# RWKV time mixing and top-two mixture-of-experts block with adaptive layer norm

A Trainium2 kernel in raw Bass, and a series of changes to it. Each change is traced through the code, then its result is given.

The first phase walks the 4096 tokens in eight chunks of 512: the vector engine normalises and runs the RWKV recurrence as scans, the scalar engine supplies the exponentials and the modulation, and the tensor engine does the projections, transposes and ranking matmuls. Every second chunk `route` picks two experts per token, and the GPSIMD queue scatters the rows from `hrow` into per-expert regions of `rows_d`. The second phase runs `NT` = 72 row tiles through a skewed pipeline of gate/up, SiLU, transpose, down and weighing, with `X` and `yy` in rings of `RING` slots and `xT`, `sg`, `hh` and `hhT` in pairs. Hand-offs between engines are counting semaphores, whose thresholds mostly follow the chunk, pair or tile number. At the end both choices of each token are reloaded, summed, gated and added to the residual.

## The inputs

The reference program's inputs, by name, type and shape:

~~~text
L0_attn_x: float32 [16, 256, 128]
L0_attn_time_decay: float32 [1, 1, 128]
L0_attn_time_first: float32 [1, 1, 128]
L0_attn_time_mix_k: float32 [1, 1, 128]
L0_attn_time_mix_v: float32 [1, 1, 128]
L0_attn_time_mix_r: float32 [1, 1, 128]
L0_attn_Wk: float32 [128, 128]
L0_attn_Wv: float32 [128, 128]
L0_attn_Wr: float32 [128, 128]
L0_attn_Wo: float32 [128, 128]
L0_ffn_gate_w: float32 [8, 128]
L0_ffn_w1: float32 [8, 512, 128]
L0_ffn_w2: float32 [8, 128, 512]
L0_ffn_w3: float32 [8, 512, 128]
L0_c: float32 [16, 128]
L0_wmod: float32 [128, 768]
~~~

## The kernel

This version passes the check below.

~~~python
from contextlib import ExitStack
import concourse.bass as bass
from concourse import mybir
F32 = mybir.dt.float32
BF16 = mybir.dt.bfloat16
I32 = mybir.dt.int32
U32 = mybir.dt.uint32
ALU = mybir.AluOpType
ACT = mybir.ActivationFunctionType
AX_X = mybir.AxisListType.X
P = 128
B, T, C = 16, 256, 128
TOKENS = B * T
E, F = 8, 512
FB = F // P
CHUNK = 512
SEQS = CHUNK // T
TILES = CHUNK // P
NCH = TOKENS // CHUNK
PAIRT = 2 * TILES
REGION = TOKENS + P
DUMMY = E * REGION
ROW = C + 2
NT = 72
RING = 8
PAIR_DMAS = 16 * 2 * TILES
NEG = -1e38
DROP = -3e38
NOWHERE = 1 << 20
EPS = 1e-5
JITTER2 = 0.02
assert (2 * TOKENS + E * (P - 1)) // P <= NT and NT % RING == 0
def bc(ap, axis, n):
    u = ap.unsqueeze(axis)
    shape = list(u.shape)
    shape[axis] = n
    return u.to_broadcast(shape)
def block_program(nc, x_d, par_d, wproj_d, gatew_d, w1_d, w3_d, w2_d, cT_d, wmod_d, out_d):
    with ExitStack() as ctx:
        def sb(name, shape, dt=F32):
            return ctx.enter_context(nc.sbuf_tensor(name, shape, dt))
        sems = {}
        def S(name):
            if name not in sems:
                sems[name] = ctx.enter_context(nc.semaphore(name))
            return sems[name]
        rows_d = nc.dram_tensor("expert_rows", [DUMMY + P, ROW], F32, kind="Internal").ap()
        y_d = nc.dram_tensor("choice_rows", [2 * TOKENS, C], F32, kind="Internal").ap()
        gates_d = nc.dram_tensor("gate_scratch", [B, 2 * C], F32, kind="Internal").ap()
        bank = [ctx.enter_context(nc.psum_tensor(f"bank{i}", [P, 512], F32)) for i in range(8)]
        pK, pV, pR, pXn, pXn2, pBack, pAttn, pSmall = bank
        pGate, pUp, pHt, pXt, pY = bank[0:2], bank[2:4], bank[4:6], bank[6], bank[7]
        pLogit = pSmall[:, 0:TILES * E]
        pRank = pSmall[:, 64:64 + PAIRT * E]
        pCount = pSmall[:, 192:192 + E]
        ident = sb("ident", [P, P])
        before = sb("before", [P, P], BF16)
        ones = sb("ones", [P, P], BF16)
        ones8 = sb("ones8", [P, E])
        eps = sb("eps", [P, 1])
        par = sb("par", [P, 5])
        wproj = sb("wproj", [P, 4, C])
        wnow = sb("wnow", [P, 3, C])
        wprev = sb("wprev", [P, 3, C])
        gatew = sb("gatew", [P, E])
        w1 = sb("w1", [P, E * F])
        w3 = sb("w3", [P, E * F])
        w2 = sb("w2", [P, E * F])
        cT = sb("cT", [P, B])
        cexp = sb("cexp", [P, B])
        cinv = sb("cinv", [P, B])
        csilu = sb("csilu", [P, B])
        wmod = sb("wmod", [P, 6 * C])
        mods = sb("mods", [P, 4, B])
        gsign = sb("gsign", [B, 2 * C])
        gabs = sb("gabs", [B, 2 * C])
        graw = sb("graw", [B, 2 * C])
        gone = sb("gone", [B, 2 * C])
        gfix = sb("gfix", [B, 2 * C])
        gates = sb("gates", [P, B, 2, C])
        wog = sb("wog", [P, B, C])
        edecay = sb("edecay", [P, 1])
        wdecay = sb("wdecay", [P, 1])
        prio = sb("prio", [P, E])
        ereg = sb("ereg", [P, E])
        eoff = sb("eoff", [P, E])
        thr = sb("thr", [P, TOKENS // P])
        pcol = sb("pcol", [P, 2])
        ids = sb("ids", [P, 2, TOKENS // P], I32)
        padrow = sb("padrow", [P, ROW])
        xs = sb("xs", [P, TOKENS // P, C])
        bn1 = sb("bn1", [P, TILES, 6])
        mv1 = sb("mv1", [P, TILES, 2])
        lnv1 = sb("lnv1", [P, TILES])
        rstd1 = sb("rstd1", [P, TILES])
        bn2 = sb("bn2", [P, TILES, 6])
        mv2 = sb("mv2", [P, TILES, 2])
        lnv2 = sb("lnv2", [P, TILES])
        rstd2 = sb("rstd2", [P, TILES])
        xn = sb("xn", [P, TILES, C])
        xn2 = sb("xn2", [P, TILES, C])
        hT = sb("hT", [P, SEQS, T + 1])
        h2T = sb("h2T", [P, CHUNK])
        pmax = sb("pmax", [P, SEQS, T + 1])
        z = sb("z", [P, CHUNK])
        arg = sb("arg", [P, 4, CHUNK])
        fac = sb("fac", [P, 4, CHUNK])
        fv = sb("fv", [P, CHUNK])
        ev = sb("ev", [P, CHUNK])
        sa_ = sb("state_a", [P, CHUNK + 1])
        sb_ = sb("state_b", [P, CHUNK + 1])
        num0 = sb("num0", [P, CHUNK])
        num = sb("num", [P, CHUNK])
        den0 = sb("den0", [P, CHUNK])
        den1 = sb("den1", [P, CHUNK])
        den = sb("den", [P, CHUNK])
        rabs = sb("rabs", [P, CHUNK])
        rexp = sb("rexp", [P, CHUNK])
        lden = sb("lden", [P, CHUNK])
        garg = sb("garg", [P, CHUNK])
        gfac = sb("gfac", [P, CHUNK])
        yT = sb("yT", [P, CHUNK])
        hrow = sb("hrow", [P, 2, 2, TILES, ROW])
        LL = sb("LL", [P, 2, PAIRT, E])
        top = sb("top", [P, 2, PAIRT])
        eq = sb("eq", [P, 2, PAIRT, E])
        pick = sb("pick", [P, 2, PAIRT, E])
        pbest = sb("pbest", [P, 2, PAIRT])
        hot = sb("hot", [P, 2, PAIRT, E])
        hots = sb("hots", [P, PAIRT, E], BF16)
        dif = sb("dif", [P, 2, PAIRT, E])
        mag = sb("mag", [P, 2, PAIRT, E])
        lim = sb("lim", [P, 2, PAIRT, E])
        keep = sb("keep", [P, 2, PAIRT, E])
        dexp = sb("dexp", [P, 2, PAIRT, E])
        kexp = sb("kexp", [P, 2, PAIRT, E])
        ksum = sb("ksum", [P, 2, PAIRT])
        base = sb("base", [P, E])
        pos = sb("pos", [P, PAIRT, E])
        hpos = sb("hpos", [P, 2, PAIRT, E])
        slot = sb("slot", [P, 2, PAIRT], I32)
        cnt = sb("cnt", [P, E])
        more = sb("more", [P, E, TOKENS // P])
        ntile = sb("ntile", [P, E])
        tend = sb("tend", [P, E])
        tstart = sb("tstart", [P, E])
        padidx = sb("padidx", [P, E], I32)
        started = sb("started", [P, E])
        ended = sb("ended", [P, E])
        inside = sb("inside", [P, E])
        rbase = sb("rbase", [P, E])
        rowv = sb("rowv", [P, E])
        prod = sb("prod", [P, 2, E])
        sums = sb("sums", [P, 2])
        plan = sb("plan", [P, 2])
        table = sb("table", [1, 2, NT], I32)
        X = [sb(f"X{i}", [P, ROW]) for i in range(RING)]
        xT = [sb(f"xT{i}", [P, P]) for i in range(2)]
        sg = [sb(f"sg{i}", [P, F]) for i in range(2)]
        hh = [sb(f"hh{i}", [P, F]) for i in range(2)]
        hhT = [sb(f"hhT{i}", [P, F]) for i in range(2)]
        yy = [sb(f"yy{i}", [P, C]) for i in range(RING)]
        ych = [w[:].rearrange("p (k c) -> p k c", c=C) for w in (w1, w3)]
        fsum = sb("fsum", [P, 2, TILES, C])
        fgat = sb("fgat", [P, 2, TILES, C])
        f1, e1, f2, e2 = (fac[:, i, :] for i in range(4))
        seq2 = lambda ap: ap.rearrange("p (s t) -> p s t", s=SEQS)
        til = lambda ap: ap.rearrange("p (k c) -> p k c", k=TILES)
        def settle(eng):
            eng.sem_inc(S(f"settled_{eng.engine.name}"), 1)
        block = ctx.enter_context(nc.Block())
        def front(eng, step):
            step(0, 0)
            with eng.Fori(0, (NCH - 2) // 2, 1) as i:
                step(i * 2 + 1, 1)
                step(i * 2 + 2, 0)
            step(NCH - 1, 1)
            step(NCH, 0)
        @block.sync
        def _(sp):
            xv = x_d.rearrange("b (h p) c -> p (b h) c", p=P)
            cut = 2 * TILES
            sp.dma_start(xs[:, 0:cut, :], xv[:, 0:cut, :]).then_inc(S("x_head"), 16)
            sp.dma_start(cT[:], cT_d).then_inc(S("cond_loaded"), 16)
            sp.dma_start(wmod[:], wmod_d).then_inc(S("cond_loaded"), 16)
            sp.dma_start(par[:], par_d).then_inc(S("par_loaded"), 16)
            sp.dma_start(wproj[:], wproj_d).then_inc(S("par_loaded"), 16)
            sp.dma_start(xs[:, cut:, :], xv[:, cut:, :]).then_inc(S("x_rest"), 16)
            sp.dma_start(gatew[:], gatew_d).then_inc(S("gatew_loaded"), 16)
            sp.wait_ge(S("gfix_ready"), 1)
            sp.dma_start(gates_d, gfix[:]).then_inc(S("gates_stored"), 16)
            sp.wait_ge(S("gates_stored"), 16)
            sp.dma_start(gates[:].rearrange("p b g c -> p (b g c)"),
                         gates_d.rearrange("b g -> (b g)").partition_broadcast(P)).then_inc(S("gates_loaded"), 16)
            sp.wait_ge(S("padrow_ready"), 2)
            sp.dma_start(rows_d[DUMMY:DUMMY + P, :], padrow[:]).then_inc(S("dummy_stored"), 16)
            sp.dma_start(w1[:], w1_d).then_inc(S("experts_loaded"), 16)
            sp.dma_start(w3[:], w3_d).then_inc(S("experts_loaded"), 16)
            sp.dma_start(w2[:], w2_d).then_inc(S("experts_loaded"), 16)
            sp.wait_ge(S("dummy_stored"), 16)
            sp.wait_ge(S("pads_landed"), 16 * E)
            sp.wait_ge(S("rows_landed0"), PAIR_DMAS * NCH // 2)
            sp.wait_ge(S("rows_landed1"), PAIR_DMAS * NCH // 2)
            sp.wait_ge(S("table_ready"), 1)
            def load_tile(j, b):
                row = sp.value_load(table[0:1, 0, bass.ds(j, 1)], min_val=0, max_val=DUMMY)
                sp.dma_start(X[b][:], rows_d[bass.ds(row, P), :]).then_inc(S(f"tile_loaded{b}"), 16)
            for b in range(RING):
                load_tile(b, b)
            with sp.Fori(1, NT // RING, 1) as i:
                for b in range(RING):
                    sp.wait_ge(S(f"y_landed{b}"), i * 16)
                    load_tile(i * RING + b, b)
            for b in range(RING):
                sp.wait_ge(S(f"y_landed{b}"), 16 * NT // RING)
            yv = y_d.rearrange("(g k p) c -> p g k c", g=2, p=P)
            for c in range(NCH):
                for g in range(2):
                    sp.dma_start(ych[g][:, c * TILES:(c + 1) * TILES, :],
                                 yv[:, g, c * TILES:(c + 1) * TILES, :]).then_inc(S(f"y_loaded{c}"), 16)
            ov = out_d.rearrange("b (h p) c -> p (b h) c", p=P)
            for c in range(NCH):
                sp.wait_ge(S("out_ready"), c + 1)
                sp.dma_start(ov[:, c * TILES:(c + 1) * TILES, :],
                             xs[:, c * TILES:(c + 1) * TILES, :]).then_inc(S("out_stored"), 16)
            sp.wait_ge(S("out_stored"), 16 * NCH)
        @block.gpsimd
        def _(pool):
            pool.memset(ident[:], 0.0).then_inc(S("blank"), 1)
            pool.memset(before[:], 1.0).then_inc(S("blank"), 1)
            pool.memset(ones[:], 1.0).then_inc(S("ones_ready"), 1)
            pool.wait_ge(S("blank"), 2)
            pool.affine_select(out=ident[:], in_=ident[:], compare_op=ALU.not_equal, fill=1.0, base=0,
                               pattern=[[-1, P]], channel_multiplier=1).then_inc(S("ident_ready"), 1)
            pool.affine_select(out=before[:], in_=before[:], compare_op=ALU.is_gt, fill=0.0, base=0,
                               pattern=[[1, P]], channel_multiplier=-1).then_inc(S("before_ready"), 1)
            fl = dict(allow_small_or_imprecise_dtypes=True)
            pool.iota(prio[:], [[-1, E]], base=E, channel_multiplier=0, **fl).then_inc(S("tables"), 1)
            pool.iota(ereg[:], [[REGION, E]], base=0, channel_multiplier=0, **fl).then_inc(S("tables"), 1)
            pool.iota(eoff[:], [[F, E]], base=0, channel_multiplier=0, **fl).then_inc(S("tables"), 1)
            pool.iota(base[:], [[REGION, E]], base=0, channel_multiplier=0, **fl).then_inc(S("tables"), 1)
            pool.iota(thr[:], [[P, TOKENS // P]], base=0, channel_multiplier=0, **fl).then_inc(S("tables"), 1)
            pool.iota(pcol[:, 0:1], [[0, 1]], base=0, channel_multiplier=1, **fl).then_inc(S("tables"), 1)
            pool.iota(pcol[:, 1:2], [[0, 1]], base=0, channel_multiplier=P, **fl).then_inc(S("tables"), 1)
            pool.iota(ids[:], [[TOKENS, 2], [P, TOKENS // P]], base=0, channel_multiplier=1).then_inc(S("ids_ready"), 1)
            pool.memset(padrow[:], 0.0).then_inc(S("padrow_ready"), 1)
            pool.wait_ge(S("padrow_ready"), 1)
            pool.iota(padrow[:, C:C + 1].bitcast(I32), [[0, 1]], base=NOWHERE, channel_multiplier=0)\
                .then_inc(S("padrow_ready"), 1)
            pool.wait_ge(S("gates_loaded"), 16)
            pool.wait_ge(S("par_loaded"), 32)
            pool.tensor_tensor(wog[:], bc(wproj[:, 3, :], 1, B), gates[:, :, 0, :], ALU.mult)\
                .then_inc(S("wog_ready"), 1)
            pool.wait_ge(S("ids_ready"), 1)
            def address(q):
                for h in range(2):
                    pool.tensor_copy(hrow[:, h, :, :, C].bitcast(I32),
                                     ids[:, :, bass.ds(q * PAIRT + h * TILES, TILES)]).then_inc(S(f"dest_ready{h}"), 1)
            def scatter(q):
                for h in range(2):
                    pool.wait_ge(S(f"dest_ready{h}"), q + 1)
                pool.wait_ge(S("slots_ready"), q + 1)
                pool.wait_ge(S("rows_ready"), q * 2 + 2)
                settle(pool)
                for h in range(2):
                    for k in range(TILES):
                        for g in range(2):
                            t = h * TILES + k
                            pool.indirect_dma_start(
                                rows_d, bass.IndirectOffsetOnAxis(ap=slot[:, g, t:t + 1].bitcast(U32), axis=0),
                                hrow[:, h, g, k, :], None).then_inc(S(f"rows_landed{h}"), 16)
            address(0)
            with pool.Fori(0, NCH // 2 - 1, 1) as q:
                scatter(q)
                for h in range(2):
                    pool.wait_ge(S(f"rows_landed{h}"), q * PAIR_DMAS + PAIR_DMAS)
                settle(pool)
                address(q + 1)
            scatter(NCH // 2 - 1)
            pool.wait_ge(S("pads_ready"), 1)
            for e in range(E):
                pool.indirect_dma_start(
                    rows_d, bass.IndirectOffsetOnAxis(ap=padidx[:, e:e + 1].bitcast(U32), axis=0),
                    padrow[:], None).then_inc(S("pads_landed"), 16)
            with pool.Fori(0, NT // RING, 1) as i:
                for b in range(RING):
                    pool.wait_ge(S("y_ready"), i * RING + (b + 1))
                    settle(pool)
                    pool.indirect_dma_start(
                        y_d, bass.IndirectOffsetOnAxis(ap=X[b][:, C:C + 1].bitcast(U32), axis=0), yy[b][:], None,
                        bounds_check=2 * TOKENS - 1, oob_is_err=False).then_inc(S(f"y_landed{b}"), 16)
        @block.tensor
        def _(pe):
            pe.wait_ge(S("cond_loaded"), 32)
            pe.wait_ge(S("csilu_ready"), 1)
            for n, j in enumerate((0, 1, 3, 4)):
                pe.matmul(pAttn[:, n * B:(n + 1) * B], wmod[:, j * C:(j + 1) * C], csilu[:], start=True, stop=True)
            for n, j in enumerate((2, 5)):
                m = pe.matmul(pBack[0:B, n * C:(n + 1) * C], csilu[:], wmod[:, j * C:(j + 1) * C],
                              start=True, stop=True)
            m.then_inc(S("mods_ready"), 1)
            pe.wait_ge(S("ident_ready"), 1)
            def turn1(c, first=False):
                pe.wait_ge(S("xn_ready"), c + 1)
                if not first:
                    pe.wait_ge(S("hT_ready"), c)
                for k in range(TILES):
                    m = pe.transpose(pXn[:, k * P:(k + 1) * P], xn[:, k, :], ident[:])
                m.then_inc(S("xnT_ready"), 1)
            def project(c, n, dst, done):
                pe.matmul(seq2(dst[:]), wnow[:, n, :], hT[:, :, 1:], start=True, stop=False)
                pe.matmul(seq2(dst[:]), wprev[:, n, :], hT[:, :, 0:T], start=False, stop=True).then_inc(S(done), 1)
            def proj_k(c, first=False):
                pe.wait_ge(S("hT_ready"), c + 1)
                if not first:
                    pe.wait_ge(S("z_ready"), c)
                project(c, 0, pK, "k_ready")
            def proj_v(c, first=False):
                if not first:
                    pe.wait_ge(S("vprods_ready"), c)
                project(c, 1, pV, "v_ready")
            def proj_r(c, first=False):
                if not first:
                    pe.wait_ge(S("garg_ready"), c)
                project(c, 2, pR, "r_ready")
            def step(c, parity):
                is0 = isinstance(c, int) and c == 0
                last = isinstance(c, int) and c >= NCH - 1
                ends = isinstance(c, int) and c == NCH
                if not last:
                    turn1(c + 1)
                if not is0:
                    pe.wait_ge(S("xn2_ready"), c)
                    for k in range(TILES):
                        m = pe.transpose(pXn2[:, k * P:(k + 1) * P], xn2[:, k, :], ident[:])
                    m.then_inc(S("xn2T_ready"), 1)
                if not last:
                    proj_k(c + 1)
                if not is0:
                    pe.wait_ge(S("h2T_ready"), c)
                    for k in range(TILES):
                        m = pe.matmul(pLogit[:, k * E:(k + 1) * E], h2T[:, k * P:(k + 1) * P], gatew[:],
                                      start=True, stop=True)
                    m.then_inc(S("logits_ready"), 1)
                    for k in range(TILES):
                        m = pe.transpose(pBack[:, k * P:(k + 1) * P], h2T[:, k * P:(k + 1) * P], ident[:])
                    m.then_inc(S("back_ready"), 1)
                if not last:
                    proj_v(c + 1)
                    proj_r(c + 1)
                if not ends:
                    pe.wait_ge(S("yT_ready"), c + 1)
                    for k in range(TILES):
                        m = pe.matmul(pAttn[:, k * P:(k + 1) * P], yT[:, k * P:(k + 1) * P],
                                      wog[:, bass.ds(c * SEQS + k // (TILES // SEQS), 1), :],
                                      start=True, stop=True)
                    m.then_inc(S("attn_ready"), 1)
                if parity == 0 and not is0:
                    q1 = c // 2 if isinstance(c, int) else step.pairs + 1
                    pe.wait_ge(S("hots_ready"), q1)
                    hv = hots[:].rearrange("p t e -> p (t e)")
                    pe.matmul(pRank, before[:], hv, start=True, stop=False)
                    for d in range(1, PAIRT):
                        m = pe.matmul(pRank[:, d * E:], ones[:], hv[:, 0:(PAIRT - d) * E],
                                      start=False, stop=d == PAIRT - 1)
                    for t in range(PAIRT):
                        m = pe.matmul(pCount, ones[:], hots[:, t, :], start=t == 0, stop=t == PAIRT - 1)
                    m.then_inc(S("ranks_ready"), 1)
            pe.wait_ge(S("proj_ready"), 1)
            turn1(0, first=True)
            proj_k(0, first=True)
            proj_v(0, first=True)
            proj_r(0, first=True)
            pe.wait_ge(S("gatew_loaded"), 16)
            pe.wait_ge(S("wog_ready"), 1)
            pe.wait_ge(S("before_ready"), 1)
            pe.wait_ge(S("ones_ready"), 1)
            step(0, 0)
            with pe.Fori(0, (NCH - 2) // 2, 1) as i:
                step.pairs = i
                step(i * 2 + 1, 1)
                step(i * 2 + 2, 0)
            step(NCH - 1, 1)
            step(NCH, 0)
            pe.wait_ge(S("plan_ready"), 1)
            for n in range(2):
                m = pe.transpose(pSmall[0:1, 256 + n * NT:256 + (n + 1) * NT], plan[0:NT, n:n + 1], ident[0:NT, 0:NT])
            m.then_inc(S("planT_ready"), 1)
            pe.wait_ge(S("table_ready"), 1)
            pe.wait_ge(S("experts_loaded"), 48)
            def turn_x(j, b, u, first=False):
                pe.wait_ge(S(f"tile_loaded{b}"), u)
                if not first:
                    pe.wait_ge(S("xT_ready"), j)
                pe.transpose(pXt[:, 0:P], X[b][:, 0:C], ident[:]).then_inc(S("tile_turned"), 1)
            def gate_up(j, b, first=False):
                off = pe.value_load(table[0:1, 1, bass.ds(j, 1)], min_val=0, max_val=(E - 1) * F)
                pe.wait_ge(S("xT_ready"), j + 1)
                if not first:
                    pe.wait_ge(S("h_ready"), j - 1)
                pe.matmul(pGate[b % 2][:], xT[b % 2][:], w1[:, bass.ds(off, F)], start=True, stop=True)\
                    .then_inc(S("gate_ready"), 1)
                pe.matmul(pUp[b % 2][:], xT[b % 2][:], w3[:, bass.ds(off, F)], start=True, stop=True)\
                    .then_inc(S("up_ready"), 1)
            def turn_h(j, b, first=False):
                pe.wait_ge(S("h_ready"), j + 1)
                if not first:
                    pe.wait_ge(S("hT_done"), j - 1)
                for k in range(FB):
                    m = pe.transpose(pHt[b % 2][:, k * P:(k + 1) * P], hh[b % 2][:, k * P:(k + 1) * P], ident[:])
                m.then_inc(S("h_turned"), 1)
            def down(j, b, first=False):
                off = pe.value_load(table[0:1, 1, bass.ds(j, 1)], min_val=0, max_val=(E - 1) * F)
                pe.wait_ge(S("hT_done"), j + 1)
                if not first:
                    pe.wait_ge(S("y_ready"), j)
                for k in range(FB):
                    m = pe.matmul(pY[:, 0:C], hhT[b % 2][:, k * P:(k + 1) * P], w2[:, bass.ds(off + k * P, P)],
                                  start=k == 0, stop=k == FB - 1)
                m.then_inc(S("down_ready"), 1)
            def loads(j):
                return 16 * (j // RING + 1)
            def tile_step(s, b):
                flat = isinstance(s, int)
                if not flat or s < NT:
                    gate_up(s, b, first=flat and s < 2)
                if not flat or s + 1 < NT:
                    turn_x(s + 1, (b + 1) % RING, loads(s + 1) if flat else i * 16 + 32 + 16 * ((b + 1) // RING))
                if not flat or 0 <= s - 1 < NT:
                    turn_h(s - 1, (b - 1) % RING, first=flat and s < 3)
                if not flat or s >= 2:
                    down(s - 2, (b - 2) % RING, first=flat and s < 3)
            turn_x(0, 0, loads(0), first=True)
            for s in range(RING):
                tile_step(s, s)
            with pe.Fori(0, NT // RING - 2, 1) as i:
                for b in range(RING):
                    tile_step(i * RING + (RING + b), b)
            for s in range(NT - RING, NT + 2):
                tile_step(s, s % RING)
        @block.scalar
        def _(act):
            act.preload_act_table_set("natural_log_exp_and_others")
            act.wait_ge(S("cond_loaded"), 32)
            act.activation(cexp[:], cT[:], ACT.Exp, scale=-1.0).then_inc(S("cexp_ready"), 1)
            act.wait_ge(S("par_loaded"), 32)
            act.activation(edecay[:], par[:, 0:1], ACT.Exp).then_inc(S("edecay_ready"), 1)
            act.wait_ge(S("eps_ready"), 1)
            def inv_std(c, mv, lnv, rstd, moments, logged, ready):
                act.wait_ge(S(moments), c + 1)
                act.activation(lnv[:], mv[:, :, 1], ACT.Ln, bias=eps[:, 0:1]).then_inc(S(logged), 1)
                act.wait_ge(S(logged), c + 1)
                act.activation(rstd[:], lnv[:], ACT.Exp, scale=-0.5).then_inc(S(ready), 1)
            def std1(c):
                inv_std(c, mv1, lnv1, rstd1, "moments1_ready", "lnv1_ready", "rstd1_ready")
            def std2(c):
                inv_std(c, mv2, lnv2, rstd2, "moments2_ready", "lnv2_ready", "rstd2_ready")
            def modulate1(c, first=False):
                act.wait_ge(S("xnT_ready"), c + 1)
                if not first:
                    act.wait_ge(S("r_ready"), c)
                for s in range(SEQS):
                    m = act.activation(hT[:, s, 1:], pXn[:, s * T:(s + 1) * T], ACT.Identity,
                                       scale=mods[:, 1, bass.ds(c * SEQS + s, 1)],
                                       bias=mods[:, 0, bass.ds(c * SEQS + s, 1)])
                m.then_inc(S("hT_ready"), 1)
            def modulate2(c):
                act.wait_ge(S("xn2T_ready"), c + 1)
                for s in range(SEQS):
                    m = act.activation(h2T[:, s * T:(s + 1) * T], pXn2[:, s * T:(s + 1) * T], ACT.Identity,
                                       scale=mods[:, 3, bass.ds(c * SEQS + s, 1)],
                                       bias=mods[:, 2, bass.ds(c * SEQS + s, 1)])
                m.then_inc(S("h2T_ready"), 1)
            def step(c, parity):
                is0 = isinstance(c, int) and c == 0
                last = isinstance(c, int) and c >= NCH - 1
                ends = isinstance(c, int) and c == NCH
                if not last:
                    std1(c + 1)
                if not is0:
                    std2(c - 1)
                if not ends:
                    act.wait_ge(S("args_ready"), c * 2 + 1)
                    act.activation(fac[:, 0:2, :], arg[:, 0:2, :], ACT.Exp, scale=-1.0).then_inc(S("facs_ready"), 1)
                    act.wait_ge(S("args_ready"), c * 2 + 2)
                    act.activation(fac[:, 2:4, :], arg[:, 2:4, :], ACT.Exp).then_inc(S("facs_ready"), 1)
                    act.wait_ge(S("r_ready"), c + 1)
                    act.activation(rabs[:], pR[:], ACT.Abs).then_inc(S("rabs_ready"), 1)
                    act.wait_ge(S("rabs_ready"), c + 1)
                    act.activation(rexp[:], rabs[:], ACT.Exp, scale=-1.0).then_inc(S("rexp_ready"), 1)
                if not last:
                    modulate1(c + 1)
                if not is0:
                    modulate2(c - 1)
                if not ends:
                    act.wait_ge(S("den_ready"), c + 1)
                    act.activation(lden[:], den[:], ACT.Ln).then_inc(S("lden_ready"), 1)
                if not is0:
                    act.wait_ge(S("back_ready"), c)
                    half = (parity + 1) % 2
                    sent = (c - 1) // 2 if isinstance(c, int) else step.pairs
                    act.wait_ge(S(f"dest_ready{half}"), sent + 1)
                    for g in range(2):
                        m = act.activation(hrow[:, half, g, :, 0:C], til(pBack[:]), ACT.Copy)
                    m.then_inc(S("rows_ready"), 1)
                if not ends:
                    act.wait_ge(S("garg_ready"), c + 1)
                    act.activation(gfac[:], garg[:], ACT.Exp).then_inc(S("gfac_ready"), 1)
                if parity == 0 and not is0:
                    q1 = c // 2 if isinstance(c, int) else step.pairs + 1
                    act.wait_ge(S("dif_ready"), q1)
                    act.activation(dexp[:], dif[:], ACT.Exp).then_inc(S("dexp_ready"), 1)
            std1(0)
            act.wait_ge(S("mods_fixed"), 1)
            modulate1(0, first=True)
            step(0, 0)
            with act.Fori(0, (NCH - 2) // 2, 1) as i:
                step.pairs = i
                step(i * 2 + 1, 1)
                step(i * 2 + 2, 0)
            step(NCH - 1, 1)
            step(NCH, 0)
            act.preload_act_table(ACT.Silu)
            def take_x(j, b, first=False):
                act.wait_ge(S("tile_turned"), j + 1)
                if not first:
                    act.wait_ge(S("up_ready"), j - 1)
                act.activation(xT[b % 2][:], pXt[:, 0:P], ACT.Copy).then_inc(S("xT_ready"), 1)
            def silu(j, b, first=False):
                act.wait_ge(S("gate_ready"), j + 1)
                if not first:
                    act.wait_ge(S("h_ready"), j - 1)
                act.activation(sg[b % 2][:], pGate[b % 2][:], ACT.Silu).then_inc(S("silu_ready"), 1)
            def weigh(j, b):
                act.wait_ge(S("down_ready"), j + 1)
                act.activation(yy[b][:], pY[:, 0:C], ACT.Copy, scale=X[b][:, C + 1:C + 2]).then_inc(S("y_ready"), 1)
            def tile_step(s, b):
                flat = isinstance(s, int)
                if not flat or s < NT:
                    silu(s, b, first=flat and s < 2)
                if not flat or s + 1 < NT:
                    take_x(s + 1, (b + 1) % RING, first=flat and s < 1)
                if not flat or s >= 2:
                    weigh(s - 2, (b - 2) % RING)
            take_x(0, 0, first=True)
            for s in range(RING):
                tile_step(s, s)
            with act.Fori(0, NT // RING - 2, 1) as i:
                for b in range(RING):
                    tile_step(i * RING + (RING + b), b)
            for s in range(NT - RING, NT + 2):
                tile_step(s, s % RING)
        @block.vector
        def _(dve):
            dve.memset(eps[:], EPS).then_inc(S("eps_ready"), 1)
            dve.memset(hT[:, :, 0], 0.0)
            dve.memset(pmax[:, :, 0], NEG)
            dve.memset(sa_[:, 0:1], 0.0)
            dve.memset(sb_[:, 0:1], 0.0)
            dve.memset(ones8[:], 1.0).then_inc(S("edges_ready"), 1)
            dve.wait_ge(S("cexp_ready"), 1)
            dve.tensor_scalar_add(cinv[:], cexp[:], 1.0).then_inc(S("cond"), 1)
            dve.wait_ge(S("cond"), 1)
            dve.reciprocal(cinv[:], cinv[:]).then_inc(S("cond"), 1)
            dve.wait_ge(S("cond"), 2)
            dve.tensor_tensor(csilu[:], cT[:], cinv[:], ALU.mult).then_inc(S("csilu_ready"), 1)
            def stats(c, bn, mv, told, ready):
                for k in range(TILES):
                    m = dve.bn_stats(bn[:, k, :], xs[:, bass.ds(c * TILES + k, 1), :])
                m.then_inc(S(told), 1)
                dve.wait_ge(S(told), c + 1)
                settle(dve)
                for k in range(TILES):
                    m = dve.bn_aggr(mv[:, k, :], bn[:, k, :])
                m.then_inc(S(ready), 1)
            def stats1(c):
                stats(c, bn1, mv1, "stats1", "moments1_ready")
            def stats2(c):
                stats(c, bn2, mv2, "stats2", "moments2_ready")
            def norm(c, dst, mv, rstd, ready):
                for k in range(TILES):
                    m = dve.tensor_scalar(dst[:, k, :], xs[:, bass.ds(c * TILES + k, 1), :], mv[:, k, 0:1],
                                          rstd[:, k:k + 1], ALU.subtract, ALU.mult)
                m.then_inc(S(ready), 1)
            def norm1(c, first=False):
                dve.wait_ge(S("rstd1_ready"), c + 1)
                if not first:
                    dve.wait_ge(S("xnT_ready"), c)
                norm(c, xn, mv1, rstd1, "xn_ready")
            def norm2(c):
                dve.wait_ge(S("rstd2_ready"), c + 1)
                norm(c, xn2, mv2, rstd2, "xn2_ready")
            dve.wait_ge(S("x_head"), 16)
            stats1(0)
            norm1(0, first=True)
            dve.wait_ge(S("mods_ready"), 1)
            mp = pAttn[:, 0:4 * B].rearrange("p (m b) -> p m b", m=4)
            for m_, one in ((0, 0.0), (1, 1.0), (2, 0.0), (3, 1.0)):
                m = dve.tensor_scalar_add(mods[:, m_, :], mp[:, m_, :], one)
            m.then_inc(S("mods_fixed"), 1)
            gp = pBack[0:B, 0:2 * C]
            dve.tensor_scalar(gsign[:], gp, 0.0, 2.0, ALU.is_ge, ALU.mult).then_inc(S("gate_parts"), 1)
            dve.tensor_copy(graw[:], gp).then_inc(S("gate_parts"), 1)
            dve.wait_ge(S("gate_parts"), 2)
            dve.scalar_tensor_tensor(gabs[:], graw[:], -1.0, graw[:], ALU.mult, ALU.max).then_inc(S("gate_parts"), 1)
            dve.tensor_scalar_add(gone[:], gsign[:], -1.0).then_inc(S("gate_parts"), 1)
            dve.wait_ge(S("gate_parts"), 4)
            dve.scalar_tensor_tensor(gfix[:], gabs[:], 0.25, gone[:], ALU.max, ALU.mult).then_inc(S("gfix_ready"), 1)
            dve.wait_ge(S("par_loaded"), 32)
            for n in range(3):
                m = dve.tensor_scalar(wnow[:, n, :], wproj[:, n, :], par[:, 2 + n:3 + n], None, ALU.mult)
            m.then_inc(S("wnow_ready"), 1)
            dve.wait_ge(S("edecay_ready"), 1)
            dve.tensor_scalar(wdecay[:], edecay[:], -1.0, None, ALU.mult).then_inc(S("wdecay_ready"), 1)
            dve.wait_ge(S("wnow_ready"), 1)
            dve.tensor_tensor(wprev[:], wproj[:, 0:3, :], wnow[:], ALU.subtract).then_inc(S("proj_ready"), 1)
            dve.wait_ge(S("edges_ready"), 1)
            dve.wait_ge(S("wdecay_ready"), 1)
            dve.wait_ge(S("tables"), 7)
            def decay_args(c):
                dve.wait_ge(S("k_ready"), c + 1)
                for s in range(SEQS):
                    m = dve.tensor_tensor_scan(pmax[:, s, 1:], wdecay[:, 0:1].to_broadcast([P, T]),
                                               pK[:, s * T:(s + 1) * T], NEG, ALU.add, ALU.max)
                m.then_inc(S("pmax_ready"), 1)
                dve.wait_ge(S("pmax_ready"), c + 1)
                dve.tensor_tensor(seq2(z[:]), seq2(pK[:]), pmax[:, :, 0:T], ALU.subtract).then_inc(S("z_ready"), 1)
                dve.wait_ge(S("z_ready"), c + 1)
                dve.tensor_scalar(arg[:, 0, :], z[:], edecay[:, 0:1], 0.0, ALU.add, ALU.max)
                dve.tensor_scalar(arg[:, 1, :], z[:], par[:, 1:2], 0.0, ALU.add, ALU.max).then_inc(S("args_ready"), 1)
                dve.tensor_scalar(arg[:, 2, :], z[:], edecay[:, 0:1], 0.0, ALU.add, ALU.min)
                dve.tensor_scalar(arg[:, 3, :], z[:], par[:, 1:2], 0.0, ALU.add, ALU.min).then_inc(S("args_ready"), 1)
            def recur(c):
                dve.wait_ge(S("facs_ready"), c * 2 + 2)
                dve.wait_ge(S("v_ready"), c + 1)
                dve.tensor_tensor(fv[:], f2, pV[:], ALU.mult).then_inc(S("fv_ready"), 1)
                dve.tensor_tensor_scan(sb_[:, 1:], f1, f2, 0.0, ALU.mult, ALU.add).then_inc(S("b_ready"), 1)
                dve.wait_ge(S("fv_ready"), c + 1)
                dve.tensor_tensor_scan(sa_[:, 1:], f1, fv[:], 0.0, ALU.mult, ALU.add).then_inc(S("a_ready"), 1)
                dve.tensor_tensor(ev[:], e2, pV[:], ALU.mult).then_inc(S("vprods_ready"), 1)
                dve.wait_ge(S("b_ready"), c + 1)
                dve.tensor_tensor(den0[:], e1, sb_[:, 0:CHUNK], ALU.mult).then_inc(S("den0_ready"), 1)
                dve.wait_ge(S("a_ready"), c + 1)
                dve.tensor_tensor(num0[:], e1, sa_[:, 0:CHUNK], ALU.mult).then_inc(S("num0_ready"), 1)
                dve.wait_ge(S("den0_ready"), c + 1)
                dve.tensor_tensor(den1[:], den0[:], e2, ALU.add).then_inc(S("den1_ready"), 1)
                dve.wait_ge(S("num0_ready"), c + 1)
                dve.wait_ge(S("vprods_ready"), c + 1)
                dve.tensor_tensor(num[:], num0[:], ev[:], ALU.add).then_inc(S("num_ready"), 1)
                dve.wait_ge(S("den1_ready"), c + 1)
                dve.wait_ge(S("rexp_ready"), c + 1)
                dve.scalar_tensor_tensor(den[:], rexp[:], 1.0, den1[:], ALU.add, ALU.mult).then_inc(S("den_ready"), 1)
            ROUTE = 18
            def route(q, c1):
                n = [0]
                def link(m):
                    n[0] += 1
                    m.then_inc(S("route_step"), 1)
                    dve.wait_ge(S("route_step"), q * ROUTE + n[0])
                L1, L2 = LL[:, 0], LL[:, 1]
                def choose(g):
                    link(dve.tensor_reduce(top[:, g, :], LL[:, g], AX_X, ALU.max))
                    link(dve.tensor_tensor(eq[:, g], LL[:, g], bc(top[:, g, :], 2, E), ALU.is_equal))
                    link(dve.tensor_tensor(pick[:, g], eq[:, g], bc(prio[:], 1, PAIRT), ALU.mult))
                    link(dve.tensor_reduce(pbest[:, g, :], pick[:, g], AX_X, ALU.max))
                    link(dve.tensor_tensor(hot[:, g], pick[:, g], bc(pbest[:, g, :], 2, E), ALU.is_equal))
                choose(0)
                link(dve.scalar_tensor_tensor(L2, hot[:, 0], DROP, L1, ALU.mult, ALU.add))
                choose(1)
                dve.tensor_tensor(hots[:], hot[:, 0], hot[:, 1], ALU.add).then_inc(S("hots_ready"), 1)
                flat = lambda t: t[:].rearrange("p g t e -> p (g t) e")
                topb = bc(top[:].rearrange("p g t -> p (g t)"), 2, E)
                dve.tensor_tensor(flat(dif), flat(LL), topb, ALU.subtract).then_inc(S("dif_ready"), 1)
                link(dve.scalar_tensor_tensor(flat(mag), flat(LL), -1.0, flat(LL), ALU.mult, ALU.max))
                link(dve.tensor_tensor(flat(lim), flat(mag), topb, ALU.max))
                dve.wait_ge(S("dif_ready"), q + 1)
                link(dve.scalar_tensor_tensor(flat(keep), flat(lim), -JITTER2, flat(dif), ALU.mult, ALU.is_le))
                dve.wait_ge(S("dexp_ready"), q + 1)
                link(dve.tensor_tensor(kexp[:], keep[:], dexp[:], ALU.mult))
                link(dve.tensor_reduce(ksum[:], kexp[:], AX_X, ALU.add))
                for h in range(2):
                    dve.wait_ge(S(f"dest_ready{h}"), q + 1)
                for h in range(2):
                    dve.reciprocal(hrow[:, h, :, :, C + 1], ksum[:, :, h * TILES:(h + 1) * TILES])
                dve.wait_ge(S("ranks_ready"), q + 1)
                link(dve.tensor_tensor(pos[:], pRank.rearrange("p (t e) -> p t e", e=E), bc(base[:], 1, PAIRT),
                                       ALU.add))
                dve.tensor_tensor(base[:], base[:], pCount, ALU.add).then_inc(S("ranks_read"), 1)
                link(dve.tensor_tensor(hpos[:], hot[:], bc(pos[:], 1, 2), ALU.mult))
                with nc.allow_low_precision(reason="row numbers are whole and under 2**24"):
                    dve.tensor_reduce(slot[:], hpos[:], AX_X, ALU.add).then_inc(S("slots_ready"), 1)
                dve.wait_ge(S("ranks_read"), q + 1)
                assert n[0] == ROUTE
            def step(c, parity):
                is0 = isinstance(c, int) and c == 0
                last = isinstance(c, int) and c >= NCH - 1
                ends = isinstance(c, int) and c == NCH
                if not last:
                    stats1(c + 1)
                if not is0:
                    dve.wait_ge(S("attn_ready"), c)
                    xc = xs[:, bass.ds((c - 1) * TILES, TILES), :]
                    dve.tensor_tensor(xc, xc, til(pAttn[:]), ALU.add).then_inc(S("x1_ready"), 1)
                    dve.wait_ge(S("x1_ready"), c)
                    settle(dve)
                    stats2(c - 1)
                if not ends:
                    decay_args(c)
                if not last:
                    norm1(c + 1)
                if not is0:
                    norm2(c - 1)
                if not ends:
                    recur(c)
                    dve.wait_ge(S("lden_ready"), c + 1)
                    dve.scalar_tensor_tensor(garg[:], pR[:], 0.0, lden[:], ALU.min, ALU.subtract)\
                        .then_inc(S("garg_ready"), 1)
                if not is0:
                    half = (parity + 1) % 2
                    dve.wait_ge(S("logits_ready"), c)
                    dve.tensor_copy(LL[:, 0, half * TILES:(half + 1) * TILES, :],
                                    pLogit.rearrange("p (t e) -> p t e", e=E)).then_inc(S("logits_read"), 1)
                    dve.wait_ge(S("logits_read"), c)
                if not ends:
                    dve.wait_ge(S("gfac_ready"), c + 1)
                    if not is0:
                        dve.wait_ge(S("attn_ready"), c)
                    dve.tensor_tensor(yT[:], num[:], gfac[:], ALU.mult).then_inc(S("yT_ready"), 1)
                if parity == 0 and not is0:
                    route(c // 2 - 1 if isinstance(c, int) else step.pairs, c)
            step(0, 0)
            dve.wait_ge(S("x_rest"), 16)
            with dve.Fori(0, (NCH - 2) // 2, 1) as i:
                step.pairs = i
                step(i * 2 + 1, 1)
                step(i * 2 + 2, 0)
            step(NCH - 1, 1)
            step(NCH, 0)
            made = [0]
            def link(m):
                made[0] += 1
                m.then_inc(S("plan_step"), 1)
                dve.wait_ge(S("plan_step"), made[0])
            dve.tensor_scalar(padidx[:], base[:], pcol[:, 0:1], None, ALU.add).then_inc(S("pads_ready"), 1)
            link(dve.tensor_tensor(cnt[:], base[:], ereg[:], ALU.subtract))
            link(dve.tensor_tensor(more[:], bc(cnt[:], 2, TOKENS // P), bc(thr[:], 1, E), ALU.is_gt))
            link(dve.tensor_reduce(ntile[:], more[:], AX_X, ALU.add))
            link(dve.tensor_tensor_scan(tend[:], ones8[:], ntile[:], 0.0, ALU.mult, ALU.add))
            link(dve.tensor_tensor(tstart[:], tend[:], ntile[:], ALU.subtract))
            link(dve.tensor_scalar(started[:], tstart[:], pcol[:, 0:1], None, ALU.is_le))
            link(dve.tensor_scalar(ended[:], tend[:], pcol[:, 0:1], None, ALU.is_le))
            link(dve.tensor_tensor(inside[:], started[:], ended[:], ALU.subtract))
            link(dve.scalar_tensor_tensor(rbase[:], tstart[:], -float(P), ereg[:], ALU.mult, ALU.add))
            link(dve.tensor_scalar(rowv[:], rbase[:], pcol[:, 1:2], None, ALU.add))
            link(dve.tensor_tensor(prod[:, 0, :], inside[:], rowv[:], ALU.mult))
            link(dve.tensor_tensor(prod[:, 1, :], inside[:], eoff[:], ALU.mult))
            link(dve.tensor_reduce(sums[:], prod[:], AX_X, ALU.add))
            dve.tensor_copy(plan[:, 1:2], sums[:, 1:2])
            dve.scalar_tensor_tensor(plan[:, 0:1], ended[:, E - 1:E], float(DUMMY), sums[:, 0:1],
                                     ALU.mult, ALU.add).then_inc(S("plan_ready"), 1)
            dve.wait_ge(S("planT_ready"), 1)
            dve.tensor_copy(table[:].rearrange("p n t -> p (n t)"), pSmall[0:1, 256:256 + 2 * NT])\
                .then_inc(S("table_ready"), 1)
            def hidden(j, b, first=False):
                dve.wait_ge(S("silu_ready"), j + 1)
                dve.wait_ge(S("up_ready"), j + 1)
                if not first:
                    dve.wait_ge(S("h_turned"), j - 1)
                dve.tensor_tensor(hh[b % 2][:], sg[b % 2][:], pUp[b % 2][:], ALU.mult).then_inc(S("h_ready"), 1)
            def take_h(j, b, first=False):
                dve.wait_ge(S("h_turned"), j + 1)
                if not first:
                    dve.wait_ge(S("down_ready"), j - 1)
                dve.tensor_copy(hhT[b % 2][:], pHt[b % 2][:]).then_inc(S("hT_done"), 1)
            hidden(0, 0, first=True)
            for j in range(1, RING):
                hidden(j, j, first=j < 2)
                take_h(j - 1, j - 1, first=j < 3)
            with dve.Fori(0, NT // RING - 1, 1) as i:
                for u in range(RING):
                    hidden(i * RING + (RING + u), u)
                    take_h(i * RING + (RING + u - 1), (u + RING - 1) % RING)
            take_h(NT - 1, NT - 1)
            for c in range(NCH):
                ks = slice(c * TILES, (c + 1) * TILES)
                b = c % 2
                dve.wait_ge(S(f"y_loaded{c}"), 32)
                dve.tensor_tensor(fsum[:, b], ych[0][:, ks, :], ych[1][:, ks, :], ALU.add).then_inc(S("fsum"), 1)
                dve.wait_ge(S("fsum"), c + 1)
                gb = bc(gates[:, c * SEQS:(c + 1) * SEQS, 1, :], 2, TILES // SEQS)
                dve.tensor_tensor(fgat[:, b].rearrange("p (s k) c -> p s k c", s=SEQS),
                                  fsum[:, b].rearrange("p (s k) c -> p s k c", s=SEQS), gb, ALU.mult)\
                    .then_inc(S("fgat"), 1)
                dve.wait_ge(S("fgat"), c + 1)
                dve.tensor_tensor(xs[:, ks, :], xs[:, ks, :], fgat[:, b], ALU.add).then_inc(S("out_ready"), 1)
def kernel(L0_attn_x, L0_attn_time_decay, L0_attn_time_first, L0_attn_time_mix_k, L0_attn_time_mix_v,
           L0_attn_time_mix_r, L0_attn_Wk, L0_attn_Wv, L0_attn_Wr, L0_attn_Wo, L0_ffn_gate_w, L0_ffn_w1,
           L0_ffn_w2, L0_ffn_w3, L0_c, L0_wmod):
    import numpy as np
    import concourse.bacc as bacc
    from concourse.bass_utils import run_bass_kernel_spmd
    a = np.asarray
    arrays = {
        "x": a(L0_attn_x),
        "par": np.stack([a(v).reshape(-1) for v in (L0_attn_time_decay, L0_attn_time_first, L0_attn_time_mix_k,
                                                    L0_attn_time_mix_v, L0_attn_time_mix_r)], 1),
        "wproj": np.stack([a(w).T for w in (L0_attn_Wk, L0_attn_Wv, L0_attn_Wr, L0_attn_Wo)], 1),
        "gatew": a(L0_ffn_gate_w).T,
        "w1": a(L0_ffn_w1).transpose(2, 0, 1).reshape(P, E * F),
        "w3": a(L0_ffn_w3).transpose(2, 0, 1).reshape(P, E * F),
        "w2": a(L0_ffn_w2).reshape(E, C, FB, P).transpose(3, 0, 2, 1).reshape(P, E * F),
        "cT": a(L0_c).T,
        "wmod": a(L0_wmod),
    }
    arrays = {k: np.ascontiguousarray(v) for k, v in arrays.items()}
    nc = bacc.Bacc("TRN2", target_bir_lowering=False, num_devices=1)
    aps = [nc.dram_tensor("in_" + k, v.shape, mybir.dt.from_np(v.dtype), kind="ExternalInput").ap()
           for k, v in arrays.items()]
    out = nc.dram_tensor("out", (B, T, C), F32, kind="ExternalOutput").ap()
    block_program(nc, *aps, out)
    r = run_bass_kernel_spmd(nc, [{"in_" + k: v for k, v in arrays.items()}], core_ids=[0])
    return r.results[0]["out"]
~~~

## The check

Each version is built for the chip and then run in the instruction-level simulator with its race detector on. The run must end, and the outputs must be finite and agree with the reference within bounds. A version can fail by a data race (a PSUM bank conflict among them), a semaphore race, a deadlock, NaN or inf, wrong values, a read of memory that it has not written, or a refusal by the build. The simulator fills memory that was never written with NaN and refuses most reads of bytes that still belong to an earlier tile.

## Change 1, to the kernel above

~~~diff
--- before.py
+++ after.py
@@ -464,8 +464,10 @@
                                        scale=mods[:, 1, bass.ds(c * SEQS + s, 1)],
                                        bias=mods[:, 0, bass.ds(c * SEQS + s, 1)])
                 m.then_inc(S("hT_ready"), 1)
-            def modulate2(c):
+            def modulate2(c, first=False):
                 act.wait_ge(S("xn2T_ready"), c + 1)
+                if not first:
+                    act.wait_ge(S("back_ready"), c)
                 for s in range(SEQS):
                     m = act.activation(h2T[:, s * T:(s + 1) * T], pXn2[:, s * T:(s + 1) * T], ACT.Identity,
                                        scale=mods[:, 3, bass.ds(c * SEQS + s, 1)],
@@ -491,7 +493,7 @@
                 if not last:
                     modulate1(c + 1)
                 if not is0:
-                    modulate2(c - 1)
+                    modulate2(c - 1, first=isinstance(c, int) and c == 1)
                 if not ends:
                     act.wait_ge(S("den_ready"), c + 1)
                     act.activation(lden[:], den[:], ACT.Ln).then_inc(S("lden_ready"), 1)
@@ -499,7 +501,7 @@
                     act.wait_ge(S("back_ready"), c)
                     half = (parity + 1) % 2
                     sent = (c - 1) // 2 if isinstance(c, int) else step.pairs
-                    act.wait_ge(S(f"dest_ready{half}"), sent + 1)
+                    act.wait_ge(S(f"rows_landed{half}"), sent * (16 * 2 * TILES))
                     for g in range(2):
                         m = act.activation(hrow[:, half, g, :, 0:C], til(pBack[:]), ACT.Copy)
                     m.then_inc(S("rows_ready"), 1)
~~~

The change adds a `back_ready` wait to `modulate2` unless `first` is set, and makes the scalar engine wait on `rows_landed{half}` instead of `dest_ready{half}` before it writes `hrow`. Two things are to be checked: whether the `rows_landed{half}` count covers every scatter still reading that half of `hrow`, and whether the `back_ready` count in `modulate2` is reached before the tensor engine needs the new `h2T`.

`scatter(q)` issues `TILES` times 2 = 8 indirect DMAs per half, each adding 16 to `rows_landed{h}`, so 128 per pair. Before pair `sent` is written the wait asks for `sent * (16 * 2 * TILES)`, the whole count of pairs 0 to `sent` - 1. `scatter(sent)` needs the `rows_ready` that these very writes raise, so no later DMA fills the count; the Trainium skill's DMA page treats only a full count as landed data. `address` writes column `C` and the activation writes `0:C`, so the old `dest_ready` wait protected these bytes only through the `rows_landed` waits in front of `address(q + 1)`. The last scalar input of `scatter(sent - 1)` is `dexp_ready` at the end of step 2·`sent`, before the waiting step.

In step c, `modulate2(c - 1, ...)` waits for `back_ready` at c - 1. The tensor engine raises it on its last `h2T` transpose of step c - 1, and asks for `h2T_ready` at c only in step c. The scalar engine's own step c - 1 already waited for that count before copying `pBack`. In step 1 `c` is a loop expression, so `first` is false, and the wait is for 0.

Verdict: it passes the check.

Result: the version passed the check.

## Change 2, to the kernel above

~~~diff
--- before.py
+++ after.py
@@ -22,7 +22,7 @@
 DUMMY = E * REGION
 ROW = C + 2
 NT = 72
-RING = 8
+RING = 4
 PAIR_DMAS = 16 * 2 * TILES
 NEG = -1e38
 DROP = -3e38
@@ -773,13 +773,16 @@
                     dve.wait_ge(S("down_ready"), j - 1)
                 dve.tensor_copy(hhT[b % 2][:], pHt[b % 2][:]).then_inc(S("hT_done"), 1)
             hidden(0, 0, first=True)
-            for j in range(1, RING):
-                hidden(j, j, first=j < 2)
-                take_h(j - 1, j - 1, first=j < 3)
+            hidden(1, 1, first=True)
+            take_h(0, 0, first=True)
+            hidden(2, 2)
+            take_h(1, 1, first=True)
+            hidden(3, 3)
+            take_h(2, 2)
             with dve.Fori(0, NT // RING - 1, 1) as i:
                 for u in range(RING):
                     hidden(i * RING + (RING + u), u)
-                    take_h(i * RING + (RING + u - 1), (u + RING - 1) % RING)
+                    take_h(i * RING + (RING + u - 1), (u + 3) % RING)
             take_h(NT - 1, NT - 1)
             for c in range(NCH):
                 ks = slice(c * TILES, (c + 1) * TILES)
~~~

The change sets `RING` to 4 and writes out the vector engine's opening `hidden` and `take_h` calls by hand. Two things are to be checked: whether each `X[b]` and `yy[b]` is reused only after the `y_landed{b}` of its earlier tile, with no wait depending on later work, and whether the written-out calls and the `Fori` take every tile once with the right `first` flags.

Load j into slot `b` = j % 4 follows `sp.wait_ge(S(f"y_landed{b}"), i * 16)` with i = j // 4, so the scatter of tile j - 4 has added its full 16. That scatter, the last reader of `X[b]` and `yy[b]`, follows `y_ready` from `weigh(j - 4)`, which stands behind `down` and `turn_x` of the same tile. `weigh(j)` refills `yy[b]` only behind `down(j)`, which descends from `tile_loaded{b}` of tile j. `down(j - 4)` and `weigh(j - 4)` belong to step j - 2 of their engines and `turn_x(j)` to step j - 1, so each load depends only on earlier steps.

The written-out calls run `hidden` for tiles 0 to 3 and `take_h` for 0 to 2. The `Fori` makes 72 // 4 - 1 = 17 trips: `hidden` 4 to 71, `take_h` 3 to 70; `take_h(NT - 1, NT - 1)` adds 71. `(u + 3) % RING` has the parity of 4i + 3 + u, and the buffers go by `b % 2`. `first` marks tiles 0 and 1 in both functions, which have no tile two back.

Verdict: it passes the check.

Result: the version passed the check.

## Change 3, on top of change 2

~~~diff
--- before.py
+++ after.py
@@ -22,7 +22,7 @@
 DUMMY = E * REGION
 ROW = C + 2
 NT = 72
-RING = 4
+RING = 8
 PAIR_DMAS = 16 * 2 * TILES
 NEG = -1e38
 DROP = -3e38
~~~

The change sets `RING` back to 8 and leaves the vector engine's written-out opening calls and the `(u + 3) % RING` index as they are. Two things are to be checked: whether the `hhT` and `pHt` buffers that `(u + 3) % RING` selects match the tile `take_h` is given, and whether the opening calls and the `Fori` together run `hidden` and `take_h` for every tile.

`take_h` uses its index only as `b % 2`. In the `Fori` the tile is 8i + 7 + u, and `(u + 3) % RING` with `RING` 8 has the same parity as u + 7, so `hhT` and `pHt` match the tile.

The written-out calls stop at `hidden(3, 3)` and `take_h(2, 2)`. The `Fori` now starts at `hidden(i * RING + (RING + u), u)` with i = u = 0, which is tile 8, so `hidden` 4 to 7 and `take_h` 3 to 6 are never issued. `h_ready` stands at 4 when `hidden` for tile 8 waits for `silu_ready` at 9.

The tensor engine reaches step 5: `gate_up` passes with `h_ready` at 4, `turn_x(6)` passes, and `turn_h(4)` waits for `h_ready` at 5. `down(3)` comes after it, so `down_ready` stays at 3. The scalar engine does `silu(5)` and `take_x(6)`, then `weigh(3)` waits for `down_ready` at 4, with `silu_ready` at 6. The vector engine needs `silu(8)`, which is behind that `weigh`, and the next `h_ready` is behind the vector engine's wait: the circle is closed.

Verdict: it deadlocks.

Result: the version deadlocked.

~~~text
DeadlockException: Deadlock detected!
simulate(): machine quiescent with 6 timeline(s) still parked — deadlock:
  Core 0: PE waits for DVE, DVE waits for ACT, ACT waits for PE.
  The program has branches, so an instruction said to be still to come may never run.
  Core 0: PE is stuck at I-1167 (EventSemaphore, just before kernel.py:410): h_ready (Sem182) is 4 and must be >= 5. DVE I-3714 (TensorTensor, kernel.py:769) would add 1, but comes 2 instructions after I-3710, where DVE is stuck; 7 more instructions would add to it.
  Core 0: DVE is stuck at I-3710 (EventSemaphore, just before kernel.py:769): silu_ready (Sem205) is 6 and must be >= 9. ACT I-2860 (Activation, kernel.py:533) would add 1, but comes 2 instructions after I-2857, where ACT is stuck; 17 more instructions would add to it.
[cut]
~~~

## Change 4, on top of change 2

~~~diff
--- before.py
+++ after.py
@@ -545,10 +545,10 @@
             take_x(0, 0, first=True)
             for s in range(RING):
                 tile_step(s, s)
-            with act.Fori(0, NT // RING - 2, 1) as i:
+            with act.Fori(0, NT // RING - 1, 1) as i:
                 for b in range(RING):
                     tile_step(i * RING + (RING + b), b)
-            for s in range(NT - RING, NT + 2):
+            for s in (NT, NT + 1):
                 tile_step(s, s % RING)
         @block.vector
         def _(dve):
~~~

The change gives the scalar engine's expert `Fori` one more iteration and shortens the flat steps after it to `NT` and `NT + 1`. Two things are to be checked: whether `weigh` fills the right `yy[b]` once for every tile across the `Fori` and the flat steps, and whether every `tile_turned` count that `take_x` waits for in the `Fori` is reached by the tensor engine.

The flat steps 0 to 3 name `weigh` for tiles 0 and 1. The `Fori` makes 72 // 4 - 1 = 17 trips, s = 4 to 71, naming tiles 2 to 69, and `NT` and `NT + 1` name 70 and 71. Tile 4i + 2 + b goes to slot `(b - 2) % RING`, which is its number modulo 4, so the written indices give each tile one slot.

In the `Fori` s is an expression, so `flat` is false and `if not flat or s + 1 < NT:` is always taken. At s = 71 it calls `take_x(72)`, which waits for `tile_turned` at 73. The tensor engine turns tile 0 before its steps and tile s + 1 in steps 0 to 70; its step 71 is flat and skips the call. That makes 72 increments in all.

`weigh` for tile 69 stands behind this wait, so `y_ready` stays at 69. The tensor engine's `down(70)` needs 70, and the GPSIMD loop needs 70 for tile 69. `y_landed1` therefore never gets its last 16, so no `y_loaded` comes and the vector engine's final sum cannot start.

Verdict: it deadlocks.

Result: the version deadlocked.

~~~text
DeadlockException: Deadlock detected!
simulate(): machine quiescent with 17 timeline(s) still parked — deadlock:
  core 0 I-1907: parked on SemWait { wait: SyncWait { sync_type: semaphore, id: 170, ant_name: Some("tile_turned"), wait_mode: sem_ge_reg, wait_value: None, wait_reg: Some("Activation_tmp_1904") }, receive_overhead_ns: 4 }
  core 0 I-225: parked on SemWait { wait: SyncWait { sync_type: semaphore, id: 120, ant_name: Some("y_landed1"), wait_mode: sem_ge_imm, wait_value: Some(288), wait_reg: None }, receive_overhead_ns: 0 }
  core 0 I-2638: parked on SemWait { wait: SyncWait { sync_type: semaphore, id: 123, ant_name: Some("y_loaded0"), wait_mode: sem_ge_imm, wait_value: Some(32), wait_reg: None }, receive_overhead_ns: 7 }
[cut]
~~~

## Change 5, to the kernel above

~~~diff
--- before.py
+++ after.py
@@ -420,24 +420,27 @@
                 m.then_inc(S("down_ready"), 1)
             def loads(j):
                 return 16 * (j // RING + 1)
-            def tile_step(s, b):
-                flat = isinstance(s, int)
-                if not flat or s < NT:
-                    gate_up(s, b, first=flat and s < 2)
-                if not flat or s + 1 < NT:
-                    turn_x(s + 1, (b + 1) % RING, loads(s + 1) if flat else i * 16 + 32 + 16 * ((b + 1) // RING))
-                if not flat or 0 <= s - 1 < NT:
-                    turn_h(s - 1, (b - 1) % RING, first=flat and s < 3)
-                if not flat or s >= 2:
-                    down(s - 2, (b - 2) % RING, first=flat and s < 3)
             turn_x(0, 0, loads(0), first=True)
-            for s in range(RING):
-                tile_step(s, s)
-            with pe.Fori(0, NT // RING - 2, 1) as i:
-                for b in range(RING):
-                    tile_step(i * RING + (RING + b), b)
-            for s in range(NT - RING, NT + 2):
-                tile_step(s, s % RING)
+            for s in (0, 1):
+                gate_up(s, s, first=True)
+                turn_x(s + 1, s + 1, loads(s + 1))
+                if s == 1:
+                    turn_h(0, 0, first=True)
+            with pe.Fori(0, (NT - RING) // RING, 1) as i:
+                for u in range(RING):
+                    s, b = i * RING + (2 + u), 2 + u
+                    gate_up(s, b)
+                    turn_x(s + 1, (b + 1) % RING, i * 16 + (16 + 16 * ((b + 1) // RING)))
+                    turn_h(s - 1, b - 1)
+                    down(s - 2, b - 2)
+            for s in range(NT - 2, NT + 2):
+                if s < NT:
+                    gate_up(s, s % RING)
+                if s + 1 < NT:
+                    turn_x(s + 1, (s + 1) % RING, loads(s + 1))
+                if s - 1 < NT:
+                    turn_h(s - 1, (s - 1) % RING)
+                down(s - 2, (s - 2) % RING)
         @block.scalar
         def _(act):
             act.preload_act_table_set("natural_log_exp_and_others")
~~~

The change replaces the tensor engine's `tile_step` with a two-step opening, a `Fori` starting at step 2, and a tail starting at `NT - 2`. Two things are to be checked: whether the count passed to `turn_x` in the `Fori` equals the `tile_loaded{b}` value for that tile's load, and whether the opening, the `Fori` and the tail together run every step from 0 to `NT + 1` once.

In the `Fori`, b = 2 + u runs from 2 to 9 and the tile turned is s + 1 = 8i + b + 1. Its slot is `(b + 1) % RING`, and `loads` of that tile is 16·(i + (b + 1) // 8 + 1). The count passed, `i * 16 + (16 + 16 * ((b + 1) // RING))`, is the same number, so each `turn_x` waits for its own load.

The opening runs steps 0 and 1. The `Fori` makes (72 - 8) // 8 = 8 trips of 8 steps, s = 2 to 65. The tail is `range(NT - 2, NT + 2)`, steps 70 to 73, so steps 66 to 69 do not exist.

At the end of step 65 the tensor engine has issued `gate_up` for tiles 0 to 65 and `turn_x` up to 66. `gate_ready` is 66, and `take_x(66)` brings `xT_ready` to 67. The next call is `gate_up(70)`, which waits for `xT_ready` at 71. The scalar engine's step 66 opens with `silu(66)`, which waits for `gate_ready` at 67. The next `gate_ready` increment is behind the wait in `gate_up(70)`, and `take_x(67)` to `take_x(70)` are behind `silu(66)`, so neither engine moves.

Verdict: it deadlocks.

Result: the version deadlocked.

~~~text
DeadlockException: Deadlock detected!
simulate(): machine quiescent with 5 timeline(s) still parked — deadlock:
  Core 0: ACT waits for PE, PE waits for ACT.
  The program has branches, so an instruction said to be still to come may never run.
  Core 0: ACT is stuck at I-2206 (EventSemaphore, just before kernel.py:536): gate_ready (Sem180) is 66 and must be >= 67. PE I-1581 (Matmult, kernel.py:401) would add 1, but comes 2 instructions after I-1576, where PE is stuck; 1 more instruction would add to it.
  Core 0: PE is stuck at I-1576 (EventSemaphore, just before kernel.py:401): xT_ready (Sem179) is 67 and must be >= 71. ACT I-2210 (Activation, kernel.py:531) would add 1, but comes 3 instructions after I-2206, where ACT is stuck; 4 more instructions would add to it.
[cut]
~~~
